# Shorter weight-preparation prologue: EARLY and START each lowered by one in the masked conditional matmul

A Trainium2 kernel in raw Bass, reviewed for correctness before it was run.

## The reference

~~~python
import numpy as np
import jax
import jax.numpy as jnp
def _softmax(x, axis=-1):
    return jax.nn.softmax(x, axis=axis)
def _gelu(x):
    return jax.nn.gelu(x, approximate=True)
def _silu(x):
    return jax.nn.silu(x)
def _sigmoid(x):
    return jax.nn.sigmoid(x)
def _layernorm(x, axis=-1, eps=1e-05):
    m = jnp.mean(x, axis=axis, keepdims=True)
    v = jnp.var(x, axis=axis, keepdims=True)
    return (x - m) / jnp.sqrt(v + eps)
def _scatter_add(tgt, idx, src, axis=0):
    return tgt.at[idx].add(src)
def _segment_sum(src, seg, n):
    return jax.ops.segment_sum(src, seg, n)
kernel_name = 'mk_cond_resid_d1_seqx_r2_b8e4bc'
def setup_inputs(seed: int=0):
    np.random.seed(seed)
    _w = jnp.asarray
    def _rec_inputs():
        import jax
        import jax.numpy as jnp
        _rk = jax.random.key(seed)
        x = 7.22e-05 + 1 * jax.random.normal(jax.random.fold_in(_rk, 1), (128, 128, 512), jnp.float32)
        _lenS = 128 - jax.random.randint(jax.random.fold_in(_rk, 7), (128,), 0, max(1, 128 // 4) + 1, jnp.int32)
        _lenS2 = 128 - jax.random.randint(jax.random.fold_in(_rk, 8), (128,), 0, max(1, 128 // 4) + 1, jnp.int32)
        cond_8 = jax.random.uniform(jax.random.fold_in(_rk, 11), (128, 8), jnp.float32, 0.0, 0.999837)
        return (x, cond_8)
    x, cond_8 = _rec_inputs()
    def _L0_cond_setup():
        import jax, jax.numpy as jnp
        import numpy as np
        key = jax.random.key(seed)
        k1, k2, k3, k4, k5 = jax.random.split(key, 5)
        B, N, T, O, G = (32, 128, 512, 512, 8)
        x = jax.random.normal(k1, (B, N, T), dtype=jnp.float32)
        y = jax.random.uniform(k2, (B, G), dtype=jnp.float32)
        weight = jax.random.normal(k3, (G, O, T), dtype=jnp.float32) * (1.0 / np.sqrt(T))
        mask = jax.random.uniform(k4, (O, T), dtype=jnp.float32)
        bias = jax.random.normal(k5, (O,), dtype=jnp.float32)
        return {'x': x, 'y': y, 'weight': weight, 'mask': mask, 'bias': bias}
    _L0_cond_all = _L0_cond_setup()
    _L0_cond_in = {k: v for k, v in _L0_cond_all.items() if k in ('weight', 'mask', 'bias')}
    del _L0_cond_all
    return {'x': x, 'cond_8': cond_8, 'L0_cond_weight': _L0_cond_in['weight'], 'L0_cond_mask': _L0_cond_in['mask'], 'L0_cond_bias': _L0_cond_in['bias']}
def reference(x, cond_8, L0_cond_weight, L0_cond_mask, L0_cond_bias):
    import jax
    import jax.numpy as jnp
    def _L0_cond_ref(x, y, weight, mask, bias):
        import jax, jax.numpy as jnp
        import numpy as np
        masked_w = weight * mask[None, :, :]
        w_bot = jnp.einsum('bg,got->bot', y, masked_w)
        return jnp.einsum('bnt,bot->bno', x, w_bot) + bias
    x = x + _L0_cond_ref(x, cond_8, L0_cond_weight, L0_cond_mask, L0_cond_bias)
    return x
_drawn_inputs = setup_inputs
def setup_inputs(seed=0):
    import zlib
    import numpy as np
    out = dict(_drawn_inputs(seed))
    spreads = {}
    factors = {}
    for name, (base, spread) in spreads.items():
        noise = np.random.default_rng([zlib.crc32(name.encode()), seed]).standard_normal(out[name].shape)
        drawn = base * np.exp(spread * noise) if base else spread * noise
        out[name] = jnp.asarray(drawn.astype(out[name].dtype))
    for name, factor in factors.items():
        out[name] = (out[name] * factor).astype(out[name].dtype)
    return out
~~~

## The kernel before

This version passed the check below.

~~~python
import concourse.bass as bass
from concourse import mybir
from contextlib import ExitStack
NB, NN, NT, NO, NG = 128, 128, 512, 512, 8
P = 128
BB = 32
BATCHES = NB // BB
SLICE = 128
SLICES = NO // SLICE
KT = NT // P
OJ = 2
OG = 8
CO = OG * OJ
CS = SLICE // CO
ROWS = NG * OJ
QUAD = 2 * ROWS
PAIRED = ((0, 2), (2, 0))
PROD = 6
KROWS = PROD * ROWS
BANK = 512
CW = OG * P
LC = 2
RING = (8, 4)
GB = BANK // NN
GROUPS = BB // GB
UNITS = BATCHES * SLICES
CHUNKS = KT * CS
LOADS = CHUNKS // LC
BURST = CHUNKS // GROUPS
PIECES = SLICES * KT
HW = CW // 2
HALVES = 2 * PIECES
EARLY = 15
RAW = (5, 3)
PARTS = (6, 2)
MK = 2
XPRE = 4
Y_AT = 3
START = 7
EACH = 2
S1B = 4
S2B = 4
Y_STEPS = 5 + 3 * OJ
X_AT = [2 + 17 * g // 10 for g in range(GROUPS)]
def cond_resid_kernel(nc: bass.Bass, x, w, mask, y, bias, pick, out, scratch):
    fp32 = mybir.dt.float32
    bf16 = mybir.dt.bfloat16
    ALU = mybir.AluOpType
    ACT = mybir.ActivationFunctionType
    assert HW == BANK and BB * OJ * OG == BANK and BURST == S1B
    tasks = []
    emitted = {"first": 0, "rest": 0, "store": 0}
    def advance(kind, n):
        n = min(n, HALVES)
        tasks.extend((kind, h) for h in range(emitted[kind], n))
        emitted[kind] = max(emitted[kind], n)
    def duplicate(c):
        tasks.extend(("dup", m) for m in range(c // LC, min(c + BURST, UNITS * CHUNKS) // LC))
    def stage1(c):
        tasks.extend(("s1", c + i) for i in range(BURST))
    def prepare(n):
        for _ in range(n):
            h = emitted["first"]
            advance("store", h - 1)
            advance("rest", h)
            advance("first", h + 1)
    prepare(Y_AT)
    tasks.append(("y", 0))
    prepare(START - Y_AT)
    duplicate(0)
    for c in range(0, CHUNKS, BURST):
        stage1(c)
        duplicate(c + BURST)
        if c % CS + BURST == CS:
            prepare(EACH)
    alone = emitted["rest"]
    for g in range(UNITS * GROUPS):
        c = (g + GROUPS) * BURST
        h = emitted["first"]
        if c < UNITS * CHUNKS:
            stage1(c)
        advance("rest", h)
        advance("first", h + 1)
        duplicate(c + BURST)
        advance("store", h)
        advance("rest", h + 1)
        tasks.append(("s2", g))
    ctx = ExitStack()
    with ctx:
        def sb(name, shape, dt):
            return ctx.enter_context(nc.sbuf_tensor(name, shape, dt))
        def sem(name):
            return ctx.enter_context(nc.semaphore(name))
        WB = KT * BB * SLICE
        wbot = [sb(f"wbot{i}", [P, WB], fp32) for i in range(2)]
        xs = sb("xs", [P, BB, KT, NN], fp32)
        wring = sb("wring", [KROWS, RING[1], LC * CW], bf16)
        ydiag = sb("ydiag", [KROWS, NB, OJ], bf16)
        mask_sb = sb("mask_sb", [P, KT, SLICE], fp32)
        bias_sb = sb("bias_sb", [P, SLICES], fp32)
        def wtile(u):
            return wbot[u % 2][:, :].rearrange("p (k b o) -> p k b o", k=KT, b=BB)
        def staged(g):
            u, gg = divmod(g, GROUPS)
            return wtile(u)[:, KT - 1, gg * GB:(gg + 1) * GB, :]
        words = LC * CW // 2
        assert RING[0] * words <= WB // 2
        ring = ([wbot[1][0:KROWS, i * words:(i + 1) * words].bitcast(bf16) for i in range(RING[0])],
                [wring[:, i, :] for i in range(RING[1])])
        def load_slot(m):
            late = m >= LOADS
            at, n = m - (LOADS if late else 0), RING[late]
            return ring[late][at % n], at % n + (RING[0] if late else 0), at // n + 1, m - n if at >= n else None
        room = [WB // 2]
        def early(words):
            room[0] += words
            assert room[0] <= WB
            return wbot[1][:, room[0] - words:room[0]]
        raw = ([early(HW) for _ in range(RAW[0])],
               [sb(f"raw{i}", [P, HW], fp32)[:, :] for i in range(RAW[1])])
        parts = ([early(3 * HW // 2).bitcast(bf16).rearrange("p (j c) -> p j c", j=3) for _ in range(PARTS[0])],
                 [sb(f"parts{i}", [P, 3, HW], bf16)[:, :, :] for i in range(PARTS[1])])
        def slot(ring, h):
            late = h >= EARLY
            h0 = EARLY if late else 0
            n = len(ring[late])
            return ring[late][(h - h0) % n], h - n if h - n >= h0 else None
        y_rep = wbot[0][0:KROWS, 0:NB]
        y_rest = wbot[0][0:KROWS, NB:2 * NB]
        y_sum = wbot[0][0:KROWS, 2 * NB:4 * NB].rearrange("p (o b) -> p o b", o=OJ)
        pick_sb = wbot[0][0:KROWS, 7 * NB:7 * NB + 3 * OJ]
        y_bf = [wbot[0][0:KROWS, (4 + i) * NB:(4 + i) * NB + NB // 2].bitcast(bf16) for i in range(3)]
        ps1 = [ctx.enter_context(nc.psum_tensor(f"ps1_{i}", [P, BANK], fp32)) for i in range(S1B)]
        ps2 = [ctx.enter_context(nc.psum_tensor(f"ps2_{i}", [P, BANK], fp32)) for i in range(S2B)]
        s_const = sem("s_const")
        s_raw = [sem(f"s_raw{i}") for i in range(RAW[0] + RAW[1])]
        s_mask = [sem(f"s_mask{i}") for i in range(KT // MK)]
        s_w1 = sem("s_w1")
        s_rest = sem("s_rest")
        s_restp = sem("s_restp")
        s_w2 = sem("s_w2")
        s_w3 = sem("s_w3")
        s_scr = [sem(f"s_scr{i}") for i in range(HALVES)]
        s_y = sem("s_y")
        s_wring = [sem(f"s_wring{i}") for i in range(sum(RING))]
        s_pair = [sem(f"s_pair{i}") for i in range(sum(RING))]
        s_dup = [sem(f"s_dup{i}") for i in range(2)]
        s_s1 = sem("s_s1")
        s_ev = sem("s_ev")
        s_x = [sem(f"s_x{i}") for i in range(GROUPS)]
        s_s2 = sem("s_s2")
        s_o = sem("s_o")
        s_out = [sem(f"s_out{i}") for i in range(2)]
        block = ctx.enter_context(nc.Block())
        def scratch_written(eng, h):
            eng.wait_ge(s_scr[h], 16)
        def raw_loaded(eng, h):
            late = h >= EARLY
            h0 = EARLY if late else 0
            i, turn = (h - h0) % RAW[late], (h - h0) // RAW[late]
            eng.wait_ge(s_raw[i + (RAW[0] if late else 0)], 16 * (turn + 1))
        def load_raw(eng, h):
            dst, before = slot(raw, h)
            if before is not None:
                eng.wait_ge(s_w3, before + 1)
            late = h >= EARLY
            i = (h - (EARLY if late else 0)) % RAW[late] + (RAW[0] if late else 0)
            eng.dma_start(dst, w[h // 2, :, h % 2 * HW:(h % 2 + 1) * HW]).then_inc(s_raw[i], 16)
        def duplicate_quadrant(eng, m, copy):
            at, i, turn, _ = load_slot(m)
            eng.wait_ge(s_wring[i], 16 * turn)
            copy(at[2 * QUAD:KROWS, :], at[0:QUAD, :]).then_inc(s_dup[m % 2], 1)
        def subtract_w1(eng, h, done):
            src = slot(raw, h)[0]
            raw_loaded(eng, h)
            eng.wait_ge(s_w1, h + 1)
            eng.tensor_tensor(src, src, slot(parts, h)[0][:, 0, :], ALU.subtract).then_inc(done, 1)
        def rest_made(eng, h):
            if h < alone:
                eng.wait_ge(s_rest, h + 1)
            else:
                eng.wait_ge(s_restp, h - alone + 1)
        @block.sync
        def _(eng):
            def load_mask(u, i):
                if u:
                    eng.wait_ge(s_ev, (u - 1) * CHUNKS + (i + 1) * MK * CS)
                eng.dma_start(mask_sb[:, i * MK:(i + 1) * MK, :], mask[u % SLICES, :, i * MK:(i + 1) * MK, :])\
                   .then_inc(s_mask[i], 16)
            def load_chunks(m):
                u, c = divmod(m * LC, CHUNKS)
                k, c = divmod(c, CS)
                piece = (u % SLICES) * KT + k
                if u < SLICES:
                    scratch_written(eng, 2 * piece)
                    scratch_written(eng, 2 * piece + 1)
                to, i, _, before = load_slot(m)
                if before is not None:
                    eng.wait_ge(s_s1, (before + 1) * LC)
                at, row = scratch[piece, 0, c:c + LC, :], CS * CW
                w1_w2 = bass.AP(tensor=at.tensor, offset=at.offset, ap=[[row, QUAD], [1, LC * CW]])
                w1_w3 = bass.AP(tensor=at.tensor, offset=at.offset,
                                ap=[[row, ROWS], [2 * ROWS * row, 2], [1, LC * CW]])
                eng.dma_start(to[0:QUAD, :], w1_w2).then_inc(s_wring[i], 16)
                eng.dma_start(to[QUAD:2 * QUAD, :], w1_w3).then_inc(s_pair[i], 16)
            def load_x(batch, g):
                if batch:
                    eng.wait_ge(s_o, (SLICES * batch - 1) * GROUPS + g + 1)
                eng.dma_start(xs[:, g * GB:(g + 1) * GB, :, :], x[batch, :, g * GB:(g + 1) * GB, :, :])\
                   .then_inc(s_x[g], 16)
            loaded = 0
            for loaded in range(RAW[0]):
                load_raw(eng, loaded)
                if loaded == 1:
                    load_x(0, 0)
            loaded += 1
            for at, rows, repeats in ((0, ROWS, OJ), (ROWS, ROWS, OJ), (QUAD, QUAD, 2 * OJ),
                                      (2 * QUAD, ROWS, OJ), (2 * QUAD + ROWS, ROWS, OJ)):
                eng.dma_start(y_rep[at:at + rows, :],
                              bass.AP(tensor=y.tensor, offset=y.offset,
                                      ap=[[NB, NG], [0, repeats], [1, NB]])).then_inc(s_const, 16)
            eng.dma_start(pick_sb, pick).then_inc(s_const, 16)
            load_mask(0, 0)
            load_mask(0, 1)
            eng.dma_start(bias_sb[:, :], bias).then_inc(s_const, 16)
            issued = 0
            for g in range(1, XPRE):
                load_x(0, g)
            for kind, i in tasks:
                if kind == "store":
                    while loaded < HALVES and (slot(raw, loaded)[1] is None or slot(raw, loaded)[1] <= i):
                        load_raw(eng, loaded)
                        loaded += 1
                if kind == "s1":
                    while issued < UNITS * LOADS and i >= LC * (issued + 1 - RING[issued >= LOADS]):
                        load_chunks(issued)
                        issued += 1
                    if i >= MK * CS and i % (MK * CS) == BURST:
                        load_mask(*divmod(i // (MK * CS) - 1 + KT // MK, KT // MK))
                if kind == "s2":
                    if i < GROUPS - XPRE:
                        load_x(0, i + XPRE)
                    for batch in range(1, BATCHES):
                        at = i - (batch * SLICES - 1) * GROUPS
                        if at in X_AT:
                            load_x(batch, X_AT.index(at))
        @block.gpsimd
        def _(eng):
            for kind, h in tasks:
                if kind == "rest":
                    src, to = slot(raw, h)[0], slot(parts, h)[0]
                    if h >= alone:
                        subtract_w1(eng, h, s_restp)
                    rest_made(eng, h)
                    eng.wait_ge(s_w2, h + 1)
                    eng.tensor_tensor(to[:, 2, :], src, to[:, 1, :], ALU.subtract).then_inc(s_w3, 1)
        @block.scalar
        def _(eng):
            def store_out(g):
                u, gg = divmod(g, GROUPS)
                eng.wait_ge(s_o, g + 1)
                eng.dma_start(out[u, :, gg * GB:(gg + 1) * GB, :], staged(g)).then_inc(s_out[u % 2], 16)
            for kind, i in tasks:
                if kind == "first":
                    to, before = slot(parts, i)
                    if before is not None:
                        scratch_written(eng, before)
                    raw_loaded(eng, i)
                    eng.activation(to[:, 0, :], slot(raw, i)[0], ACT.Copy).then_inc(s_w1, 1)
                if kind == "rest":
                    rest_made(eng, i)
                    eng.activation(slot(parts, i)[0][:, 1, :], slot(raw, i)[0], ACT.Copy).then_inc(s_w2, 1)
                if kind == "store":
                    eng.wait_ge(s_w3, i + 1)
                    eng.dma_start(scratch[i // 2].rearrange("j p c -> p j c")[:, :, i % 2 * HW:(i % 2 + 1) * HW],
                                  slot(parts, i)[0]).then_inc(s_scr[i], 16)
                if kind == "dup" and i % 2 == 1:
                    duplicate_quadrant(eng, i, lambda to, src: eng.activation(to, src, ACT.Copy))
                if kind == "s2" and i:
                    store_out(i - 1)
            store_out(UNITS * GROUPS - 1)
            for i in range(2):
                eng.wait_ge(s_out[i], 16 * GROUPS * (UNITS // 2))
            for h in range(HALVES):
                scratch_written(eng, h)
        @block.vector
        def _(eng):
            steps = [0]
            def step(ins):
                steps[0] += 1
                ins.then_inc(s_y, 1)
                eng.wait_ge(s_y, steps[0])
            def block_diagonal_y():
                eng.wait_ge(s_const, 16 * 7)
                step(eng.tensor_copy(y_bf[0], y_rep))
                step(eng.tensor_tensor(y_rest, y_rep, y_bf[0], ALU.subtract))
                step(eng.tensor_copy(y_bf[1], y_rest))
                step(eng.tensor_tensor(y_rest, y_rest, y_bf[1], ALU.subtract))
                step(eng.tensor_copy(y_bf[2], y_rest))
                for o in range(OJ):
                    step(eng.tensor_scalar(y_sum[:, o, :], y_bf[0], pick_sb[:, o:o + 1], None, ALU.mult))
                    step(eng.scalar_tensor_tensor(out=y_sum[:, o, :], in0=y_bf[1],
                                                  scalar=pick_sb[:, OJ + o:OJ + o + 1],
                                                  in1=y_sum[:, o, :], op0=ALU.mult, op1=ALU.add))
                    step(eng.scalar_tensor_tensor(out=ydiag[:, :, o], in0=y_bf[2],
                                                  scalar=pick_sb[:, 2 * OJ + o:2 * OJ + o + 1],
                                                  in1=y_sum[:, o, :], op0=ALU.mult, op1=ALU.add))
                assert steps[0] == Y_STEPS
            for kind, i in tasks:
                if kind == "y":
                    block_diagonal_y()
                if kind == "rest" and i < alone:
                    subtract_w1(eng, i, s_rest)
                if kind == "dup" and i % 2 == 0:
                    duplicate_quadrant(eng, i, eng.tensor_copy)
                if kind == "s1":
                    u, c = divmod(i, CHUNKS)
                    k, c = divmod(c, CS)
                    eng.wait_ge(s_s1, i + 1)
                    eng.wait_ge(s_mask[k // MK], 16 * (u + 1))
                    if u >= 2 and k == KT - 1 and c == 0:
                        eng.wait_ge(s_out[u % 2], 16 * GROUPS * (u // 2))
                    if u >= 2 and k == 0 and c == 0:
                        eng.wait_ge(s_s2, GROUPS * (u - 1))
                    if u == 1 and k == KT // 2 and c == 0:
                        for h in range(EARLY):
                            scratch_written(eng, h)
                    outs = slice(c * CO, (c + 1) * CO)
                    m = mask_sb[:, k, outs].rearrange("p (g o) -> p g o", o=OJ)
                    eng.tensor_tensor(
                        wtile(u)[:, k, :, outs].rearrange("p b (g o) -> p g b o", o=OJ),
                        ps1[i % S1B][:, :].rearrange("p (g b o) -> p g b o", g=OG, o=OJ),
                        m.unsqueeze(2).to_broadcast([P, OG, BB, OJ]), ALU.mult).then_inc(s_ev, 1)
                if kind == "s2":
                    u, gg = divmod(i, GROUPS)
                    sl = u % SLICES
                    eng.wait_ge(s_s2, i + 1)
                    eng.scalar_tensor_tensor(
                        out=staged(i), in0=ps2[i % S2B][:, :].rearrange("p (b n) -> p b n", b=GB),
                        scalar=bias_sb[:, sl:sl + 1], in1=xs[:, gg * GB:(gg + 1) * GB, sl, :],
                        op0=ALU.add, op1=ALU.add).then_inc(s_o, 1)
        @block.tensor
        def _(eng):
            for kind, i in tasks:
                if kind == "s1":
                    m, batch = i // LC, i // CHUNKS // SLICES
                    if i == 0:
                        eng.wait_ge(s_y, Y_STEPS)
                    at, j, turn, _ = load_slot(m)
                    if i % LC == 0:
                        eng.wait_ge(s_wring[j], 16 * turn)
                        eng.wait_ge(s_pair[j], 16 * turn)
                        eng.wait_ge(s_dup[m % 2], m // 2 + 1)
                    if i >= S1B:
                        eng.wait_ge(s_ev, i - S1B + 1)
                    for og in range(OG):
                        cols, row = BB * OJ, (i % LC) * CW + og * P
                        ins = eng.matmul(ps1[i % S1B][:, og * cols:(og + 1) * cols],
                                         at[:, row:row + P],
                                         ydiag[:, batch * BB:(batch + 1) * BB, :]
                                         .rearrange("p b o -> p (b o)"), start=True, stop=True)
                    ins.then_inc(s_s1, 1)
                if kind == "s2":
                    u, gg = divmod(i, GROUPS)
                    if gg == 0:
                        eng.wait_ge(s_ev, (u + 1) * CHUNKS)
                    eng.wait_ge(s_x[gg], 16 * (u // SLICES + 1))
                    if i >= S2B:
                        eng.wait_ge(s_o, i - S2B + 1)
                    for b in range(GB):
                        for k in range(KT):
                            ins = eng.matmul(ps2[i % S2B][:, b * NN:(b + 1) * NN],
                                             wtile(u)[:, k, gg * GB + b, :], xs[:, gg * GB + b, k, :],
                                             start=(k == 0), stop=(k == KT - 1))
                    ins.then_inc(s_s2, 1)
def kernel(x, cond_8, L0_cond_weight, L0_cond_mask, L0_cond_bias):
    import numpy as np
    import concourse.bacc as bacc
    from concourse.bass_utils import run_bass_kernel_spmd
    fp32 = mybir.dt.float32
    nc = bacc.Bacc("TRN2", target_bir_lowering=False, num_devices=1, dynamic_dma_scratch_size=64)
    a = {
        "x": np.asarray(x).reshape(BATCHES, BB, NN, KT, P).transpose(0, 4, 1, 3, 2),
        "w": np.asarray(L0_cond_weight).reshape(NG, SLICES, CS, OG, OJ, KT, P)
        .transpose(1, 5, 0, 4, 2, 3, 6).reshape(PIECES, P, CW),
        "mask": np.asarray(L0_cond_mask).reshape(SLICES, SLICE, KT, P).transpose(0, 3, 2, 1),
        "y": np.asarray(cond_8).T,
        "bias": np.asarray(L0_cond_bias).reshape(SLICES, SLICE).T,
    }
    pick = np.zeros((KROWS, 3, OJ), np.float32)
    for r in range(QUAD):
        pick[r, 0, r % OJ] = 1
        pick[QUAD + r, PAIRED[r % 2][1], r // 2 % OJ] = 1
        pick[2 * QUAD + r, 1, r % OJ] = 1
    a["pick"] = pick.reshape(KROWS, 3 * OJ)
    arrays, aps = {}, {}
    for name, v in a.items():
        arrays[f"in_{name}"] = v = np.ascontiguousarray(v)
        aps[name] = nc.dram_tensor(f"in_{name}", v.shape, mybir.dt.from_np(v.dtype), kind="ExternalInput").ap()
    out = nc.dram_tensor("out", (UNITS, SLICE, BB, NN), fp32, kind="ExternalOutput").ap()
    scratch = nc.dram_tensor("w_parts", (PIECES, 3, P, CW), mybir.dt.bfloat16, kind="Internal").ap()
    cond_resid_kernel(nc, aps["x"], aps["w"], aps["mask"], aps["y"], aps["bias"], aps["pick"],
                      out, scratch)
    r = run_bass_kernel_spmd(nc, [arrays], core_ids=[0])
    got = r.results[0]["out"].reshape(BATCHES, SLICES, SLICE, BB, NN)
    return np.ascontiguousarray(got.transpose(0, 3, 4, 1, 2)).reshape(NB, NN, NO)
~~~

## The change

The kernel splits each fp32 weight half-piece into three bf16 parts, parks them in DRAM scratch, and reloads them for the first matmul stage. Early halves use raw and parts buffers laid over `wbot[1]`; later halves use dedicated buffers. The change prepares six halves instead of seven before the first stage-1 burst, so the tensor engine starts sooner. `EARLY` drops from 15 to 14 so that the switch to dedicated buffers still falls where the prologue ends.

~~~diff
--- before.py
+++ after.py
@@ -29,15 +29,15 @@
 BURST = CHUNKS // GROUPS
 PIECES = SLICES * KT
 HW = CW // 2
 HALVES = 2 * PIECES
-EARLY = 15
+EARLY = 14
 RAW = (5, 3)
 PARTS = (6, 2)
 MK = 2
 XPRE = 4
 Y_AT = 3
-START = 7
+START = 6
 EACH = 2
 S1B = 4
 S2B = 4
 Y_STEPS = 5 + 3 * OJ
~~~

## The check

The check is the build for the chip, then a run in the instruction-level simulator with its race detector on. The run must end, and the outputs must be finite and agree with the reference within bounds. The ways it can end:

A. it passes
B. a data race: two accesses to the same memory (SBUF, PSUM or DRAM) that nothing orders, a PSUM bank conflict among them
C. a semaphore race: a wait that different increments can meet, or an increment or clear that is not ordered with a wait and can change what the wait sees
D. deadlock or hang: instructions wait on each other for ever, whether the build finds the cycle, the simulator stops, or the run times out
E. NaN or inf turns up in an output or on the way
F. wrong values: finite, but they differ from the reference by more than the check allows
G. a read of memory that was never written or still holds another tile's data, or an access out of bounds
H. the build refuses the kernel: no space, an operand or instruction that the hardware rules do not allow, or a check of the builder such as low-precision accumulation
I. the chip stops the program with an error

## The review, before the run

**Task list.** `prepare(3)`, then `y`, then `prepare(3)` emit firsts 0–5, rests 0–4 and stores 0–3. Four `prepare(EACH)` calls follow, after s1 7, 15, 23 and 31. The totals are then firsts 0–13, rests 0–12 and stores 0–11. So `alone` is 13, and 14 firsts matches `EARLY = 14`, as 15 matched 15 before. At iteration g the main loop emits first 14+g, stores up to 13+g and rests up to 14+g.

**Deadlock on the scalar queue (largest risk).** Scalar issues the stores and also runs the odd `dup` tasks. Those wait for loads that sync holds behind `scratch_written`.
- The dup for chunks 8–11, after s1 7, needs halves 2 and 3. Stores 0–3 are already queued, so the margin is now zero but sufficient.
- The dups for chunks 16, 24 and 32 need halves up to 5, 7 and 9. Each pair was stored by the preceding `prepare(2)`.
- At odd g the dup needs halves up to g+10, and stores up to g+12 precede it.

**Deadlock on the sync queue.**
- At s1 0, loads 0–7 need halves 0–3, which are stored earlier.
- At s1 2, load 8 blocks on halves 4 and 5, stored only after s1 7. That path needs loads 0–5 and raws up to 6. Loads 0–7 and raws 0–8 are already issued.
- At s1 10, load 12 blocks on halves 6 and 7. That path needs loads up to 9 and raws up to 8; loads up to 11 and raws up to 10 are out.
- At s1 26, load 16 needs halves 8 and 9. At s1 34, load 20 needs halves 10 and 11. Both pairs precede in the list.
- For later even g, load 2g+20 needs half g+11, and stores reach g+12.

**Raw buffers.** For h<14 the predecessor is h−5, guarded by `eng.wait_ge(s_w3, before + 1)`. Store 8 triggers raw 13, then raws 14–16, whose late slots are fresh. Raw 17 waits for s_w3 ≥ 15 at store 14, in g=1, before first 17 in g=3. `raw_loaded` and `load_raw` use the same index formula and each load adds 16, so each slot's semaphore count agrees.

**Parts buffers.** Early first h waits for scr[h−6]. Late first 14+g waits for scr[12+g], whose store was emitted by iteration g−1. No slot is rewritten while its DMA is in flight.

**Who subtracts.** Vector handles rests 0–12 and increments `s_rest`. Gpsimd handles 13 onward and increments `s_restp`. `rest_made` waits for h−13+1, which is 1 for h=13. Half 13 uses early buffers on gpsimd, as half 14 did before. The in-place subtract waits for `s_w1 >= h+1`, so scalar's first read is finished.

**Overlay on `wbot[1]`.** Ring loads 0–15 fill words 0–8191. Early raw and parts take 2560 + 4608 = 7168 of the other 8192. Evictions 32–47 write k=0,1, after `s_s1 >= 33` shows the ring's readers are done. Eviction 48 starts k=2 and waits for `scratch_written` on `range(EARLY)`, halves 0–13, exactly those in the overlay. Each store waits for `s_w3`, so its completion covers the raw readers too. Store 13 is emitted at g=0 and eviction 48 at g=4, so this wait cannot stall for ever.

**Tail.** First 31 falls at g=17 and store 31 at g=18. Piece 15 is first loaded at s1 114, g=20. `min(n, HALVES)` stops over-emission.

**Unchanged and safe.** The y temporaries in `wbot[0]` are consumed before s1 0 through `s_y`; `s_const` receives 7×16. PSUM slots keep their `s_ev` and `s_o` waits. Mask, x and output traffic do not depend on the constants. Shapes and allocation sizes are the same. The arithmetic is the same fp32 subtraction, with half 13 moved to another engine. Every half is written to scratch before it is read.

**Least trust:** the first-unit handoff in which store 3 must precede the dup for chunk 8; `START = 6` is the smallest value that satisfies it.

Chances: A 93%, B 2%, C 1%, D 2%, E 0.3%, F 0.7%, G 0.5%, H 0.3%, I 0.2%.

Forecast: A.

## The result

The version passed the check.

## An earlier try

An earlier version of this change deadlocked:

~~~text
DeadlockException: Deadlock detected!
simulate(): machine quiescent with 7 timeline(s) still parked — deadlock:
  core 0 I-1134: parked on SemWait { wait: SyncWait { sync_type: semaphore, id: 112, ant_name: Some("s_rest"), wait_mode: sem_ge_imm, wait_value: Some(5), wait_reg: None }, receive_overhead_ns: 8 }
  core 0 I-1308: parked on SemWait { wait: SyncWait { sync_type: semaphore, id: 154, ant_name: Some("s_wring5"), wait_mode: sem_ge_imm, wait_value: Some(16), wait_reg: None }, receive_overhead_ns: 8 }
  core 0 I-1310: parked on DeviceAcquire { device: Engine { engine: Activation, component: WAIT_STAGE }, role: OTHER, parts: DeviceParts { mask: 65535, mode: 0 } }
  core 0 I-2107: parked on SemWait { wait: SyncWait { sync_type: semaphore, id: 153, ant_name: Some("s_wring4"), wait_mode: sem_ge_imm, wait_value: Some(16), wait_reg: None }, receive_overhead_ns: 7 }
  core 0 I-2109: parked on DeviceAcquire { device: Engine { engine: DVE, component: WAIT_STAGE }, role: OTHER, parts: DeviceParts { mask: 65535, mode: 0 } }
[cut]
~~~

From that version to this one:

~~~diff
--- before.py
+++ after.py
@@ -30,13 +30,13 @@
 PIECES = SLICES * KT
 HW = CW // 2
 HALVES = 2 * PIECES
-EARLY = 13
+EARLY = 14
 RAW = (5, 3)
 PARTS = (6, 2)
 MK = 2
 XPRE = 4
 Y_AT = 3
-START = 5
+START = 6
 EACH = 2
 S1B = 4
 S2B = 4
~~~

## Which parts matter

Each of these was run through the same check:

- the change without its part at lines 33 to 33 (from `EARLY = 15`) of the kernel before: passed the check
- the change without its part at lines 39 to 39 (from `START = 7`) of the kernel before: passed the check

## Why

The riskiest line is the pair of queues that meet at store 3. The scalar engine runs both the stores and the odd `dup` tasks, in list order. The sync engine issues the chunk loads, and for the first four units each load first runs `scratch_written(eng, 2 * piece)` and `scratch_written(eng, 2 * piece + 1)`.

CS is 8 and LC is 2, so loads 4 and 5 (chunks 8 to 11) belong to piece 1 and wait for halves 2 and 3. Their `dup` tasks are emitted by `duplicate(c + BURST)` at c = 4, before the `prepare(EACH)` of that trip. Store 3 must therefore already be in the list when the prologue ends.

With `START = 6`, the last prologue call of `prepare` sees h = 5, and `advance("store", h - 1)` emits store 3. The rests through 3, on which store 3's `eng.wait_ge(s_w3, i + 1)` depends, were emitted one step earlier. So the scalar engine reaches store 3 before dup 5, `s_scr[3]` rises, and sync passes load 4.

The earlier try shows the slip. With `START = 5` the last h is 4 and the prologue ends at store 2. In the scalar queue dup 5 then stands before store 3. In the sync queue load 4 stands before load 5 and waits for `s_scr[3]`. Dup 5 waits for load 5, load 5 cannot issue before load 4, and load 4 waits for store 3, which sits behind dup 5.

The printed waits agree. `s_wring5` at 16 is the first turn of early slot 5, so m = 5, an odd task for scalar. `s_wring4` at 16 is m = 4, the vector engine's dup, going by the DVE line printed after it (the tensor engine's s1 8 has the same wait). `s_rest` at 5 is half 4, whose vector subtract stands behind dup 4, so that waiter is downstream of the cycle. The sync wait itself is not among the printed lines and is read from the code.

That try also had `EARLY = 13`. Nothing in the cycle uses a half above 4, and `EARLY` changes slots only from half 13 on, so `START` is the cause by reading. `START = 5` with `EARLY = 14` was not run.

The next three handoffs keep the same exact fit. The dups for chunks 16, 24 and 32 need halves through 5, 7 and 9. The `prepare(EACH)` calls after s1 7, 15 and 23 store through exactly 5, 7 and 9. Each would fail if `EACH` gave fewer stores (not run).

`EARLY` is looser. The runs with one part left out, `EARLY = 15` with `START = 6` and `EARLY = 14` with `START = 7`, both passed. So `EARLY` need not equal the number of firsts emitted before the main loop. The places that use it read the same constant: `slot`, `raw_loaded`, `load_raw`, and the overlay wait `for h in range(EARLY)` before the eviction that starts k = 2 of unit 1. That eviction is chunk 48, emitted at g = 4. Store 13 is emitted at g = 0 here and with `START = 7`, and store 14 at g = 1 with `EARLY = 15` and `START = 6`, so the wait is met in all three settings. Here the loads give the same order a second time: chunk 48 belongs to piece 6, and load 24 waits for halves 12 and 13 after earlier loads have waited for halves 0 to 11.

`alone` falls from 14 to 13, so half 13's first subtract moves from the vector engine to gpsimd. `subtract_w1` still waits for `s_w1`, and `rest_made` derives its semaphore and count from `alone`, so the counts follow by themselves.

The evidence does not settle whether the shorter prologue saves time.

## On a chip

The pass gives no time on a chip, and no timing of either version is shown. Half 13's subtract now runs on gpsimd, and the Trainium skill's SBUF page says such an instruction and some VectorE instructions lock each other out of a shared port pair; by the code, order rests on semaphores, so this should change speed only.

## The review in hindsight

The forecast was right. The deciding step was "Stores 0–3 are already queued, so the margin is now zero but sufficient", placed against the dup for chunks 8 to 11 on the scalar queue. The closing remark that `START = 6` is the smallest value that satisfies it agrees with the earlier try, which hung with waits on `s_wring4`, `s_wring5` and `s_rest` at just this handoff.

One remark could mislead. "14 firsts matches `EARLY = 14`, as 15 matched 15 before" reads as if the match were a condition. The two runs with one part left out break the match in both directions and pass. The review's own overlay paragraph points to a condition that the code does put on `EARLY`: the store of every half below it can complete before chunk 48's eviction, which waits for it.

## What to carry to other kernels

When a prologue is shortened in a kernel with in-order engine queues, list each engine's tasks in order and check that every producer stands before the first task on its own queue that waits, through any other queue, for its result. Count the margin in tasks: here a try with one step fewer, which also lowered `EARLY`, deadlocked where this version has an exact fit. A constant that merely coincides with another count should be tested against the waits that use it, since here `EARLY` could differ by one, either way, from the number of firsts before the main loop and still pass.
